# A change to a kernel

A Trainium2 kernel in raw Bass. Each change is traced through the code before it is run; then its result is given, and at the end why.

## The inputs

The reference program's inputs, by name, type and shape:

~~~text
L0_attn_a_x: float32 [8, 256, 128]
L0_attn_a_in_proj_w: float32 [4, 512, 128]
L0_attn_a_conv_w: float32 [4, 256, 4]
L0_attn_a_conv_b: float32 [4, 256]
L0_attn_a_x_proj_w: float32 [4, 40, 256]
L0_attn_a_dt_proj_w: float32 [4, 256, 8]
L0_attn_a_dt_proj_b: float32 [4, 256]
L0_attn_a_A_log: float32 [4, 256, 16]
L0_attn_a_D: float32 [4, 256]
L0_attn_a_out_proj_w: float32 [4, 128, 256]
L0_attn_b_w_qkv: float32 [384, 128]
L0_attn_b_b_qkv: float32 [384]
L0_attn_b_w_proj: float32 [128, 128]
L0_attn_b_b_proj: float32 [128]
L0_attn_b_pos_independent: float32 [32, 2]
L0_ffn_w_gate: float32 [352, 128]
L0_ffn_w_up: float32 [352, 128]
L0_ffn_w_down: float32 [128, 352]
~~~

## The kernel

This version passes the check below. Parts that the changes do not touch are left out, as marked.

~~~python
from contextlib import ExitStack
import numpy as np
import concourse.bass as bass
from concourse import mybir
P = 128
F32 = mybir.dt.float32
BF16 = mybir.dt.bfloat16
U32 = mybir.dt.uint32
ALU = mybir.AluOpType
ACT = mybir.ActivationFunctionType
AX = mybir.AxisListType.X
BATCH, SEQ, DIM = 8, 256, 128
TOKENS = BATCH * SEQ
TILES = TOKENS // P
# ... lines 15 to 23 left out
CH_TILES = 4
CH = CH_TILES * P
CHUNKS = TILES // CH_TILES
# ... lines 27 to 30 left out
HEADS, HD = 16, 8
STRIPS = 4
HGROUPS = HEADS // STRIPS
STRIP = P // STRIPS
ROWS = 2 * HD
SPAN = 3 * P
# ... lines 37 to 42 left out
        self.sem, self.names = sem, names.split()
# ... lines 44 to 47 left out
    def wait(self, eng, step, turn=0):
        eng.wait_ge(self.sem, self.value(step, turn))
def need(eng, sem, value):
    if not isinstance(value, int) or value > 0:
        eng.wait_ge(sem, value)
class Core:
    def __init__(self, nc, ctx):
        self.nc, self.ctx = nc, ctx
        self.resid = self.sb("resid", [P, TILES, DIM])
        self.normed = self.sb("normed", [P, TILES, DIM])
        self.ident = self.sb("ident", [P, P])
# ... lines 59 to 61 left out
        self.rstd = self.sb("rstd", [P, TILES])
# ... lines 63 to 68 left out
        self.acc = ctx.enter_context(nc.psum_tensor("acc", [P, 4 * BANK], F32))
    def sb(self, name, shape, dt=F32, ctx=None):
        return (ctx or self.ctx).enter_context(self.nc.sbuf_tensor(name, shape, dt))
    def sem(self, name):
        return self.ctx.enter_context(self.nc.semaphore(name))
    def steps(self, name, names):
        return Steps(self.sem(name), names)
class LayerNorm:
# ... lines 77 to 80 left out
    def vector(self, v):
# ... lines 82 to 89 left out
        self.dve.wait(v, "moments")
        self.act.wait(v, "rstd")
# ... lines 92 to 95 left out
    def scalar(self, a):
        nc, c = self.core.nc, self.core
        self.dve.wait(a, "moments")
        nc.scalar.activation(c.lnvar[:, :], c.meanvar[:, :, 1], ACT.Ln, bias=c.eps[:, :]).then_inc(self.act.sem, 1)
        self.act.wait(a, "log")
        nc.scalar.activation(c.rstd[:, :], c.lnvar[:, :], ACT.Exp, scale=-0.5).then_inc(self.act.sem, 1)
# ... lines 102 to 105 left out
SG = 4
NSUB = NPAIR * SUBS
HALF = P // 2
CHAN = CONV + 3 + STATE
CB, DTB, DSKIP, ALOG = CONV, CONV + 1, CONV + 2, CONV + 3
# ... lines 111 to 113 left out
class Ring:
    def __init__(self, core, banks):
        self.banks = banks
# ... lines 117 to 122 left out
        for use in self.order:
            counts[self.by_vector(use)] += 1
            self.reader[use] = counts[self.by_vector(use)]
    def plan(self, n):
        def use(kind, m):
            if 0 <= m < NPAIR:
                self.nth[kind, m] = len(self.order)
                self.order.append((kind, m))
# ... lines 131 to 139 left out
    def bank(self, kind, n):
        at = self.nth[kind, n] % 2
        return self.banks[:, at * BANK:(at + 1) * BANK]
    def wait_free(self, t, kind, n):
        at = self.nth[kind, n] - 2
        if at >= 0:
            self.wait_read(t, *self.order[at])
    def wait_filled(self, eng, kind, n):
        eng.wait_ge(self.s_full, self.nth[kind, n] + 1)
    def wait_read(self, eng, kind, n):
        use = (kind, n)
        eng.wait_ge(self.s_dve if self.by_vector(use) else self.s_act, self.reader[use])
def mamba_stage(core, x, w_xi, w_z, w_xp, w_dt, w_out, chan, ident_in, c_rows, diag_rows):
    nc, ident = core.nc, core.ident
    inj = core.acc[:, :].rearrange("p (b n) -> p b n", b=2)
    y = core.ring[:, 0:2 * BANK]
    with ExitStack() as stage:
        def sb(name, shape, dt=F32):
            return core.sb(name, shape, dt, stage)
# ... lines 159 to 186 left out
        sem = core.sem
        s_const, s_set, s_mask = sem("ident_loaded"), sem("pads_set"), sem("mask_set")
        s_x = [sem(f"x{p}_loaded") for p in range(PAIRS)]
        s_w, s_wxi, s_chan = sem("weights_loaded"), sem("in_proj_loaded"), sem("channels_loaded")
        s_taps, s_aexp, s_aneg = sem("tap_diagonals"), sem("a_exp"), sem("a_neg")
        s_stats, s_mom, s_log0, s_rstd, s_norm = (sem(f"mamba_{n}") for n in ("stats", "moments", "logvar", "rstd", "normed"))
# ... lines 193 to 207 left out
        def tiles(p):
# ... lines 209 to 217 left out
        def times_u(eng, unit, n):
# ... lines 219 to 224 left out
            dst = du[:, :, :, :].rearrange("p h e (q j r) -> p (h e) q j r", q=2, j=2)
# ... lines 226 to 228 left out
        with nc.Block(no_gpsimd_drain=True) as block:
            @block.sync
            def _(sp):
                def weights(la):
                    b = la % 2
                    sp.dma_start(wxi[:, b, :], w_xi[la]).then_inc(s_wxi, 16)
                    sp.dma_start(ch[:, b, :, :], chan[la]).then_inc(s_chan, 16)
                    sp.dma_start(wx[:, b, :, :], w_xp[la]).then_inc(s_w, 16)
                    for e in range(2):
                        sp.dma_start(wd[e * HALF:e * HALF + RANK, b, :], w_dt[la]).then_inc(s_w, 16)
                    sp.dma_start(wz[:, b, :], w_z[la]).then_inc(s_w, 16)
                    sp.dma_start(wo[:, b, :, :], w_out[la]).then_inc(s_w, 32)
                def c_store(n):
                    ring.wait_read(sp, "xp", n)
                    for e in range(2):
                        at = e * HALF + C_ROW
                        for q in range(2):
                            dst = c_rows[n % 2, :, e, :].rearrange("s (j q r) -> s q j r", j=2, q=2)[:, q]
                            sp.dma_start(dst, in_time(bc[at:at + STATE, n % 2, :])[:, :, q]).then_inc(s_scr, 16)
                    sp.wait_ge(s_scr, 64 * (n + 1))
                def c_spread(n, g):
                    if n:
                        sp.wait_ge(s_prod, (n - 1) * SUBS + 4 * g + 4)
                    rows = c_rows[n % 2, g * SG:(g + 1) * SG].rearrange("s e t -> s (e t)")
                    sp.dma_start(c_rep[:, g, :, :], rows.unsqueeze(0).broadcast_to([P, SG, PT])).then_inc(s_crep[g], 16)
                def b_store(n):
                    if n >= NPAIR:
                        return
                    ring.wait_read(sp, "bt1", n)
                    if n >= 2:
                        for half in s_bd:
                            sp.wait_ge(half, SG // 2 * (n - 1) * 16)
                    z = diag_rows[n % 2]
                    (row, _), (block, _), (one, _) = z.ap
                    for j in range(2):
                        dst = bass.AP(z.tensor, z.offset + j * HALF * row, [[row + SG * one, HALF], [block, SG * 4], [one, SG]])
                        sp.dma_start(dst, b_t[j * HALF:(j + 1) * HALF, n % 2, :, :]).then_inc(s_diag_rows, 16)
                def diagonals(G):
# ... lines 267 to 269 left out
                    sp.wait_ge(s_diag_rows, 32 * (n + 1))
                    need(sp, s_inj, 4 * (G - 1))
                    sp.dma_start(b_diag[:, G % 2], diag_rows[n % 2, :, 4 * g:4 * g + 4, :]).then_inc(s_bd[G % 2], 16)
                def zero_rows():
                    sp.wait_ge(s_zero, 1)
                    for i in range(2):
                        sp.dma_start(diag_rows[i], prod[:, 0].rearrange("p h s n -> p (h s n)").rearrange("p (a n) -> p a n", n=HALF * SG)).then_inc(s_rows0, 16)
                sp.dma_start(core.resid[:, tiles(0), :], x_t[:, tiles(0), :]).then_inc(s_x[0], 16)
                sp.dma_start(ident[:, :], ident_in).then_inc(s_const, 16)
                weights(0)
                for p in range(1, PAIRS):
                    sp.dma_start(core.resid[:, tiles(p), :], x_t[:, tiles(p), :]).then_inc(s_x[p], 16)
# ... lines 282 to 284 left out
                sp.wait_ge(s_rows0, 32)
# ... lines 286 to 291 left out
                for n in range(NPAIR):
                    diagonals(4 * n + 2)
                    if n + 1 < NPAIR:
                        c_store(n + 1)
                        c_spread(n + 1, 0)
                        if n % PAIRS == 0 and lay(n) + 1 < DEPTH:
                            if n:
                                ring.wait_filled(sp, "out", n - 1)
# ... lines 300 to 307 left out
            def _(t):
# ... lines 309 to 323 left out
                def conv(n, taps):
# ... lines 325 to 329 left out
                    for k in taps:
                        for i in range(2):
                            rows = slice(i * HALF, (i + 1) * HALF)
# ... lines 333 to 396 left out
                def inject(K):
# ... lines 398 to 405 left out
                    for q in range(2):
                        for j in range(2):
                            rows = slice(j * HALF, (j + 1) * HALF)
# ... lines 409 to 412 left out
                def add_states(G, part):
# ... lines 414 to 418 left out
                    for s in (2 * part, 2 * part + 1):
                        for i in range(2):
                            rows = slice(i * HALF, (i + 1) * HALF)
# ... lines 422 to 447 left out
                for n in range(NPAIR):
                    for k in range(SUBS):
                        K = n * SUBS + k
# ... lines 451 to 476 left out
            def _(a):
                def first_norm(p):
                    a.wait_ge(s_mom, p + 1)
                    nc.scalar.activation(core.lnvar[:, tiles(p)], core.meanvar[:, tiles(p), 1], ACT.Ln, bias=core.eps[:, :]).then_inc(s_log0, 1)
                    a.wait_ge(s_log0, p + 1)
                    nc.scalar.activation(core.rstd[:, tiles(p)], core.lnvar[:, tiles(p)], ACT.Exp, scale=-0.5).then_inc(s_rstd, 1)
# ... lines 483 to 500 left out
                def silu_u(n):
                    for h in range(HALVES):
# ... lines 503 to 507 left out
                        nc.scalar.activation(u[:, n % 2, h, :], ring.bank(kind, n), ACT.Silu,
                                             bias=ch[:, lay(n) % 2, h, CB:CB + 1]).then_inc(ring.s_act, 1)
# ... lines 510 to 524 left out
                def read_bt(n):
                    if n >= 2:
                        a.wait_ge(s_diag_rows, 32 * (n - 1))
                    for e in range(2):
                        ring.wait_filled(a, f"bt{e}", n)
                        dst = b_t[:, n % 2].rearrange("p (g a) s -> p g a s", g=SG)[:, :, 2 * e:2 * e + 2, :].rearrange("p g q s -> p q g s")
                        src = ring.bank(f"bt{e}", n)[:, 0:2 * STATE].rearrange("p (q g s) -> p q g s", q=2, s=SG)
                        nc.scalar.activation(dst, src, ACT.Copy).then_inc(ring.s_act, 1)
# ... lines 533 to 540 left out
                def softplus(n):
# ... lines 542 to 544 left out
                    nc.scalar.activation(soft[:, :, :], soft[:, :, :], ACT.Ln, bias=core.one[:, :]).then_inc(s_log, 1)
# ... lines 546 to 598 left out
                for n in range(NPAIR):
                    for k in range(SUBS):
                        K = n * SUBS + k
# ... lines 602 to 628 left out
            def _(v):
# ... lines 630 to 656 left out
                def scans(K):
# ... lines 658 to 660 left out
                    rows = inj[:, K % 2, :].rearrange("p (t s) -> p s t", s=SG)
# ... lines 662 to 672 left out
                def add_out(n):
                    ring.wait_filled(v, "out", n)
                    at = core.resid[:, tiles(n % PAIRS), :].rearrange("p t d -> p (t d)")
                    nc.vector.tensor_tensor(at, at, ring.bank("out", n), ALU.add).then_inc(ring.s_dve, 1)
# ... lines 677 to 679 left out
                nc.vector.tensor_tensor(ident_pair[:, :], ident[:, 0:HALF], ident[:, HALF:P], ALU.add).then_inc(s_mask, 1)
                v.wait_ge(s_mask, 1)
                nc.vector.tensor_copy(mask[:, :, :], ident_pair[:, :].unsqueeze(2).broadcast_to([P, HALF, SG])).then_inc(s_mask, 1)
# ... lines 683 to 688 left out
                for n in range(NPAIR):
                    for k in range(SUBS):
                        K = n * SUBS + k
# ... lines 692 to 704 left out
            def _(p):
# ... lines 706 to 723 left out
                def skip(n, h):
# ... lines 725 to 727 left out
                    nc.gpsimd.tensor_tensor(at, at, u_skip[:, h, :], ALU.add).then_inc(s_skip, 1)
                layer_weights(0)
                for n in range(NPAIR):
                    for k in range(SUBS):
                        K = n * SUBS + k
# ... lines 733 to 742 left out
class Rounder:
    def __init__(self, core, sb, tag, blocks, depth=2):
        self.core, self.blocks, self.depth = core, blocks, depth
        self.peak = sb(f"{tag}_peak", [P, depth, blocks])
# ... lines 747 to 760 left out
    def vector_scales(self, v, src, c):
        nc, i, done = self.core.nc, c % self.depth, self.s_scales
        need(v, self.s_dequant, c - self.depth + 1)
        nc.vector.tensor_reduce(self.peak[:, i, :], src, AX, ALU.max, apply_absolute_value=True).then_inc(done.sem, 1)
        done.wait(v, "max", c)
        nc.vector.tensor_scalar(self.scale[:, i, :], self.peak[:, i, :], 1.0 / 6.0, 1e-12, ALU.mult, ALU.max).then_inc(done.sem, 1)
# ... lines 767 to 788 left out
    def vector_round(self, v, c):
# ... lines 790 to 792 left out
        nc.vector.scalar_tensor_tensor(value, step, HALF_STEP, value, ALU.add, ALU.add).then_inc(self.s_round.sem, 1)
# ... lines 794 to 800 left out
class Weights:
# ... lines 802 to 810 left out
    def load(self, sp):
        sp.dma_start(self.raw[:, :], self.w_ffn).then_inc(self.s_raw, 16)
# ... lines 813 to 820 left out
    def tensor(self, t):
        nc, ring, acc, ident, deq = self.core.nc, self.core.ring, self.core.acc, self.core.ident, self.deq
# ... lines 823 to 838 left out
def ffn_stage(core, tag, w_ffn=None, attention=None):
    nc, ring, acc, ident = core.nc, core.ring, core.acc, core.ident
    core.stage = tag
    with ExitStack() as stage:
        def sb(name, shape, dt=F32):
            return core.sb(f"{tag}_{name}", shape, dt, stage)
# ... lines 845 to 852 left out
        s_stats, s_mom, s_log, s_rstd, s_norm = (core.sem(f"{tag}_{n}") for n in ("stats", "moments", "logvar", "rstd", "normed"))
# ... lines 854 to 859 left out
        def bank(t, n):
            return t[:, n * BANK:(n + 1) * BANK]
# ... lines 862 to 869 left out
        def tiles(c):
            return slice(c * CH_TILES, (c + 1) * CH_TILES)
        with nc.Block(no_gpsimd_drain=True) as block:
# ... lines 873 to 879 left out
            def _(v):
                def moments(c):
                    for i in range(c * CH_TILES, (c + 1) * CH_TILES):
                        last = nc.vector.bn_stats(core.stats[:, i, :], core.resid[:, i, :])
                    last.then_inc(s_stats, 1)
                    v.wait_ge(s_stats, c + 1)
                    for i in range(c * CH_TILES, (c + 1) * CH_TILES):
                        last = nc.vector.bn_aggr(core.meanvar[:, i, :], core.stats[:, i, :])
                    last.then_inc(s_mom, 1)
                def normalise(c):
                    v.wait_ge(s_mom, c + 1)
                    v.wait_ge(s_rstd, c + 1)
                    for i in range(c * CH_TILES, (c + 1) * CH_TILES):
                        last = nc.vector.tensor_scalar(core.normed[:, i, :], core.resid[:, i, :], core.meanvar[:, i, 0:1],
                                                       core.rstd[:, i:i + 1], ALU.subtract, ALU.mult)
                    last.then_inc(s_norm, 1)
# ... lines 896 to 907 left out
                def add(k):
                    v.wait_ge(s_down, k + 1)
                    at = resid_flat[:, k * 2 * P:(k + 1) * 2 * P]
                    nc.vector.tensor_tensor(at, at, down_bank, ALU.add).then_inc(s_add, 1)
# ... lines 912 to 983 left out
            def _(t):
                def turn_x(c):
                    t.wait_ge(qx.s_dequant, c + 1)
                    need(t, s_xTc, c)
                    for i in range(CH_TILES):
                        last = nc.tensor.transpose(ring[:, i * P:(i + 1) * P], xq[:, c % 2, i * P:(i + 1) * P], ident[:, :])
                    last.then_inc(s_xT, 1)
# ... lines 991 to 1031 left out
            def _(a):
                def rstd(c):
                    a.wait_ge(s_mom, c + 1)
                    nc.scalar.activation(core.lnvar[:, tiles(c)], core.meanvar[:, tiles(c), 1], ACT.Ln, bias=core.eps[:, :]).then_inc(s_log, 1)
                    a.wait_ge(s_log, c + 1)
                    nc.scalar.activation(core.rstd[:, tiles(c)], core.lnvar[:, tiles(c)], ACT.Exp, scale=-0.5).then_inc(s_rstd, 1)
                def copy_x(c):
                    a.wait_ge(s_xT, c + 1)
                    need(a, s_gu, (c - 1) * CH_TILES)
                    nc.scalar.activation(xqT[:, c % 2, :], ring[:, 0:CH], ACT.Copy).then_inc(s_xTc, 1)
# ... lines 1042 to 1067 left out
                copy_x(1)
                for k in range(HSTEPS + 3):
# ... lines 1070 to 1073 left out
                    if k + 1 < HSTEPS:
                        gate(k + 1)
                    if k in (2, 4):
                        copy_x(k // 2 + 1)
                    if k >= 3:
                        copy_h(k - 3)
UNITS = BATCH * HEADS // 2
# ... lines 1081 to 1087 stand in the diff
        ring, acc = core.ring, core.acc
        self.space = {"s0": ring[:, 0:2 * BANK], "s1": ring[:, 2 * BANK:4 * BANK], "t0": acc[:, 0:BANK], "t1": acc[:, BANK:2 * BANK],
                      "v": acc[:, 2 * BANK:3 * BANK], "a": acc[:, 3 * BANK:4 * BANK]}
        self.s_full = {n: core.sem(f"att_bank_{n}_filled") for n in self.space}
# ... lines 1092 to 1102 stand in the diff
        self.uses[name] += 1
    def bank(self, kind, n):
        return self.space[self.at[kind, n][0]]
    def wait_free(self, t, kind, n):
        name, nth = self.at[kind, n]
        need(t, self.s_read[name], nth)
    def fill(self, last, kind, n):
        last.then_inc(self.s_full[self.at[kind, n][0]], 1)
    def wait_filled(self, eng, kind, n):
        name, nth = self.at[kind, n]
        eng.wait_ge(self.s_full[name], nth + 1)
    def read(self, last, kind, n):
        last.then_inc(self.s_read[self.at[kind, n][0]], 1)
    def wait_read(self, eng, kind, n):
        name, nth = self.at[kind, n]
        eng.wait_ge(self.s_read[name], nth + 1)
def iteration(u):
    per, at = 2 * GROUPS // CHUNKS, []
    def piece(kind, n, count):
        if 0 <= n < count:
            at.append((kind, n))
    piece("s", u + S_LEAD, UNITS)
# ... lines 1125 to 1143 stand in the diff
    def __init__(self, core, w_qkv, w_p, b_qk, b_v, b_p, pos_q, pos_k, mask_in):
        self.wqkv = core.sb("att_wqkv", [P, 3, DIM])
        self.wp = core.sb("att_wp", [P, DIM])
        self.bqk = core.sb("att_bqk", [P, 2])
        self.bv = core.sb("att_bv", [P, DIM])
        self.bp = core.sb("att_bp", [P, DIM])
        self.mask = core.sb("att_mask", [P, P])
        self.qk = core.sb("att_qk", [P, 2, CHUNKS, HGROUPS, CH_BATCH, SEQ])
        self.pos = [pos_q, pos_k]
        self.s_load = core.sem("att_loaded")
        self.plain = [(self.wqkv[:, :, :], w_qkv), (self.wp[:, :], w_p), (self.bqk[:, :], b_qk),
                      (self.bv[:, :], b_v.unsqueeze(0).broadcast_to([P, DIM])),
                      (self.bp[:, :], b_p.unsqueeze(0).broadcast_to([P, DIM])), (self.mask[:, :], mask_in)]
        assert len(self.plain) + 2 * STRIPS == self.LOADS
    def load(self, sp):
        for dst, src in self.plain:
            sp.dma_start(dst, src).then_inc(self.s_load, 16)
        for a in range(2):
            for j in range(STRIPS):
                count = self.pos[a].shape[1]
                rows = slice(j * STRIP + HD, j * STRIP + HD + count)
                src = self.pos[a][j].unsqueeze(1).broadcast_to([count, CHUNKS, HGROUPS * CH])
                sp.dma_start(self.qk[rows, a].rearrange("p c g b n -> p c (g b n)"), src).then_inc(self.s_load, 16)
    def wait(self, eng):
        eng.wait_ge(self.s_load, self.LOADS * 16)
def attention_stage(core, tiles):
    nc, ident = core.nc, core.ident
    qk = tiles.qk
    with ExitStack() as stage:
        def sb(name, shape, dt=F32):
            return core.sb(f"att_{name}", shape, dt, stage)
# ... lines 1175 to 1181 stand in the diff
        mixed = sb("mixed", [P, 2, SEQ])
        inv = sb("inv", [P, 2, 2, STRIPS])
        ctx = sb("ctx", [P, 2, 2, DIM])
        ctxT = sb("ctxT", [P, SEQ])
# ... lines 1186 to 1192 stand in the diff
        per = 2 * GROUPS // CHUNKS
        def chunk(c):
            return slice(c * CH_TILES, (c + 1) * CH_TILES)
# ... lines 1196 to 1202 stand in the diff
            return ap.rearrange("p h (c n) -> p h c n", n=P)[:, :, 0::2, :]
        with nc.Block(no_gpsimd_drain=True) as block:
            @block.sync
            def _(sp):
                for c in range(CHUNKS):
                    for a, kind in enumerate("qk"):
# ... lines 1209 to 1215 stand in the diff
                    banks.wait_free(t, "x", c)
                    t.wait_ge(s_norm, c + 1)
                    for i in range(CH_TILES):
                        last = nc.tensor.transpose(banks.bank("x", c)[:, i * P:(i + 1) * P], core.normed[:, c * CH_TILES + i, :], ident[:, :])
                    banks.fill(last, "x", c)
                def project(a, c):
                    kind = "qk"[a]
                    banks.wait_free(t, kind, c)
                    banks.wait_read(t, "x", c)
                    banks.fill(nc.tensor.matmul(banks.bank(kind, c), tiles.wqkv[:, a, :], xT[:, :], start=True, stop=True), kind, c)
                def project_v(c):
                    banks.wait_free(t, "v", c)
                    banks.wait_read(t, "x", c)
                    for i in range(CH_TILES):
                        last = nc.tensor.matmul(banks.bank("v", c)[:, i * P:(i + 1) * P], xT[:, i * P:(i + 1) * P], tiles.wqkv[:, 2, :],
                                                start=True, stop=True)
                    banks.fill(last, "v", c)
# ... lines 1233 to 1237 left out
                def score(u, i, tile):
                    b, g, js = where(u)
                    q, k = (qk[strip(js[i]), a, b // CH_BATCH, g, b % CH_BATCH, :] for a in range(2))
                    out = score_bank(u)[:, i, :]
                    if tile == 0:
                        return nc.tensor.matmul(out[:, 0:P], q[:, 0:P], k[:, 0:P], start=False, stop=True, skip_group_check=True)
                    return nc.tensor.matmul(out[:, P:SPAN], q[:, P:], k, start=False, stop=True, skip_group_check=True)
                def score_turned(u, i, tile):
                    b, g, js = where(u)
                    q, k = (qk[strip(js[i]), a, b // CH_BATCH, g, b % CH_BATCH, :] for a in range(2))
                    out = banks.bank(f"t{i}", u)
                    if tile == 0:
                        banks.wait_free(t, f"t{i}", u)
                        nc.tensor.matmul(out[:, 0:SEQ], k[:, 0:P], q, start=True, stop=True)
                    else:
                        banks.fill(nc.tensor.matmul(out[:, SEQ:SPAN], k[:, P:], q[:, P:], start=True, stop=True), f"t{i}", u)
# ... lines 1254 to 1263 stand in the diff
                                last = score(s, i, tile)
                                if (tile, i) == (0, 1):
# ... lines 1266 to 1278 stand in the diff
                    t.wait_ge(s_ones, 1)
                    b, hg = g // HGROUPS, g % HGROUPS
                    banks.wait_read(t, "v", b // CH_BATCH)
                    om = banks.bank("mix", g)
                    for c in range(2):
                        for j in range(STRIPS):
                            rows = slice(j * STRIP, j * STRIP + HD + 1)
                            v = vals[:, 2 * b + c, hg * STRIPS + j, :]
                            pT = probs[:, g % 3, j, :]
                            if c == 0:
                                nc.tensor.matmul(om[rows, 0:SEQ], v, pT[:, 0:SEQ], start=True, stop=False, skip_group_check=True)
                            else:
                                last = nc.tensor.matmul(om[rows, P:SEQ], v, pT[:, SEQ:SPAN], start=False, stop=True, skip_group_check=True)
                    banks.fill(last, "mix", g)
                def turn_mixed(g):
                    banks.wait_free(t, "turn", g)
                    banks.wait_read(t, "mix", g)
                    for c in range(2):
                        last = nc.tensor.transpose(banks.bank("turn", g)[:, c * P:(c + 1) * P], mixed[:, g % 2, c * P:(c + 1) * P], ident[:, :])
                    banks.fill(last, "turn", g)
                def turn_context(b):
                    banks.wait_free(t, "ctx", b)
                    banks.wait_read(t, "turn", HGROUPS * (b + 1) - 1)
                    for c in range(2):
                        last = nc.tensor.transpose(banks.bank("ctx", b)[:, c * P:(c + 1) * P], ctx[:, b % 2, c, :], ident[:, :])
                    banks.fill(last, "ctx", b)
                def project_out(b):
                    banks.wait_free(t, "proj", b)
                    banks.wait_read(t, "ctx", b)
                    for c in range(2):
                        last = nc.tensor.matmul(banks.bank("proj", b)[:, c * P:(c + 1) * P], ctxT[:, c * P:(c + 1) * P], tiles.wp[:, :],
# ... lines 1310 to 1319 stand in the diff
                    both_scores(u + S_LEAD, u)
                    for kind, n in work:
                        if kind == "peak":
                            turn_peaks(n)
                        if kind == "mix":
                            mix(n)
                        if kind == "turn":
                            turn_mixed(n)
                        if kind == "ctx":
# ... lines 1329 to 1340 left out
            def _(v):
                def moments(c):
                    for i in range(c * CH_TILES, (c + 1) * CH_TILES):
                        last = nc.vector.bn_stats(core.stats[:, i, :], core.resid[:, i, :])
                    last.then_inc(s_stats, 1)
                    v.wait_ge(s_stats, c + 1)
                    for i in range(c * CH_TILES, (c + 1) * CH_TILES):
                        last = nc.vector.bn_aggr(core.meanvar[:, i, :], core.stats[:, i, :])
                    last.then_inc(s_mom, 1)
                def normalise(c):
                    v.wait_ge(s_mom, c + 1)
                    v.wait_ge(s_rstd, c + 1)
                    for i in range(c * CH_TILES, (c + 1) * CH_TILES):
                        last = nc.vector.tensor_scalar(core.normed[:, i, :], core.resid[:, i, :], core.meanvar[:, i, 0:1],
                                                       core.rstd[:, i:i + 1], ALU.subtract, ALU.mult)
                    last.then_inc(s_norm, 1)
                def values(c):
                    banks.wait_filled(v, "v", c)
                    dst = vals[:, chunk(c), :, 0:HD]
                    src = banks.bank("v", c).rearrange("p (t h d) -> p t h d", t=CH_TILES, d=HD)
                    bias = tiles.bv[:, :].rearrange("p (h d) -> p h d", d=HD).unsqueeze(1).broadcast_to([P, CH_TILES, HEADS, HD])
# ... lines 1362 to 1379 stand in the diff
                    if b >= 2:
                        banks.wait_filled(v, "ctx", b - 2)
                    src = banks.bank("turn", g)[:, 0:SEQ].rearrange("p (c j r) -> p c j r", c=2, j=STRIPS)
                    nc.vector.reciprocal(inv[:, g % 2], src[:, :, :, HD]).then_inc(s_inv, 1)
                    v.wait_ge(s_inv, g + 1)
                    dst = ctx[:, b % 2, :, hg * STRIP:(hg + 1) * STRIP].rearrange("p c (j d) -> p c j d", d=HD)
                    scale = inv[:, g % 2].unsqueeze(3).broadcast_to([P, 2, STRIPS, HD])
                    banks.read(nc.vector.tensor_tensor(dst, src[:, :, :, 0:HD], scale, ALU.mult), "turn", g)
                def add_out(b):
                    banks.wait_filled(v, "proj", b)
                    v.wait_ge(s_bias, b // CH_BATCH + 1)
                    at = core.resid[:, 2 * b:2 * b + 2, :].rearrange("p c d -> p (c d)")
# ... lines 1392 to 1407 stand in the diff
                    for kind, n in work:
                        if kind == "turn":
                            normalise_heads(n)
                        if kind == "proj":
# ... lines 1412 to 1419 stand in the diff
                def causal(u):
                    g, js = u // 2, where(u)[2]
                    banks.wait_read(p, "t0", u)
                    banks.wait_read(p, "t1", u)
                    at = probs[:, g % 3, js[0]:js[1] + 1, :].rearrange("p h (c n) -> p (h c) n", n=2 * P)[:, :, 0:P]
                    nc.gpsimd.affine_select(at, at, [[0, 4], [1, P]], ALU.is_ge, zero, base=0, channel_multiplier=-1).then_inc(s_causal, 1)
                def out_bias(c):
                    p.wait_ge(s_norm, c + 1)
                    at = core.resid[:, chunk(c), :]
                    nc.gpsimd.tensor_tensor(at, at, tiles.bp[:, :].unsqueeze(1).broadcast_to([P, CH_TILES, DIM]), ALU.add).then_inc(s_bias, 1)
                nc.gpsimd.memset(npk[:, :, :, :], 0.0).then_inc(s_npk, 1)
                nc.gpsimd.memset(vals[:, :, :, HD:HD + 1], 1.0).then_inc(s_ones, 1)
# ... lines 1432 to 1442 stand in the diff
                    a.wait_ge(s_mom, c + 1)
                    nc.scalar.activation(core.lnvar[:, chunk(c)], core.meanvar[:, chunk(c), 1], ACT.Ln, bias=core.eps[:, :]).then_inc(s_log, 1)
                    a.wait_ge(s_log, c + 1)
                    nc.scalar.activation(core.rstd[:, chunk(c)], core.lnvar[:, chunk(c)], ACT.Exp, scale=-0.5).then_inc(s_rstd, 1)
                def copy_x(c):
                    banks.wait_filled(a, "x", c)
                    if c:
                        banks.wait_filled(a, "v", c - 1)
                    banks.read(nc.scalar.activation(xT[:, :], banks.bank("x", c), ACT.Copy), "x", c)
# ... lines 1452 to 1459 stand in the diff
                        banks.wait_filled(a, "mix", g - 3)
                    for i in range(2):
                        banks.wait_filled(a, f"t{i}", u)
                        banks.read(nc.scalar.activation(probs[:, g % 3, js[i], 0:SPAN], banks.bank(f"t{i}", u)[:, 0:SPAN], ACT.Exp, scale=SCALE),
                                   f"t{i}", u)
                def copy_mixed(g):
                    banks.wait_filled(a, "mix", g)
                    if g >= 2:
                        banks.wait_filled(a, "turn", g - 2)
                    banks.read(nc.scalar.activation(mixed[:, g % 2, :], banks.bank("mix", g)[:, 0:SEQ], ACT.Copy), "mix", g)
                def copy_context(b):
                    banks.wait_filled(a, "ctx", b)
                    if b:
                        banks.wait_filled(a, "proj", b - 1)
                    banks.read(nc.scalar.activation(ctxT[:, :], banks.bank("ctx", b)[:, 0:SEQ], ACT.Copy), "ctx", b)
# ... lines 1475 to 1488 stand in the diff
                        if kind == "x":
                            copy_x(n)
                        if kind == "q":
                            add_bias(0, n)
                        if kind == "k":
                            add_bias(1, n)
                        if kind == "ctx":
                            copy_context(n)
def build(nc, x, w_xi, w_z, w_xp, w_dt, w_out, chan, ident_in, w_ffn, w_qkv, w_p, b_qk, b_v, b_p, pos_q, pos_k, mask_in, out, stages=4):
    with ExitStack() as ctx:
        core = Core(nc, ctx)
        c_rows = nc.dram_tensor("c_rows", (2, STATE, 2, SEQ), F32, kind="Internal").ap()
        diag_rows = nc.dram_tensor("diag_rows", (2, P, SG * 4, HALF * SG), F32, kind="Internal").ap()
        mamba_stage(core, x, w_xi, w_z, w_xp, w_dt, w_out, chan, ident_in, c_rows, diag_rows)
        tiles = AttentionTiles(core, w_qkv, w_p, b_qk, b_v, b_p, pos_q, pos_k, mask_in)
# ... lines 1504 to 1510 left out
def store_stage(core, out):
    s_out = core.sem("output_stored")
    with core.nc.Block() as block:
        @block.sync
        def _(sp):
            sp.dma_start(out.rearrange("b (c p) d -> p (b c) d", p=P), core.resid[:, :, :]).then_inc(s_out, 16)
            sp.wait_ge(s_out, 16)
# ... lines 1518 to 1541 left out
def attention_arrays(w_qkv, b_qkv, w_proj, b_proj, pos_independent):
# ... lines 1543 to 1545 left out
    bq, bk, bv = b_qkv.reshape(3, DIM)
# ... lines 1547 to 1551 left out
    at = np.arange(SEQ)[None, :] * freqs[:active, None].astype(np.float32).astype(np.float64)
    pairs = pos_independent.reshape(HEADS // 2, HD)
    pos = np.zeros((2, STRIPS, STRIP - HD, HGROUPS, SEQ), np.float32)
    for h in range(HEADS):
        j, g = h % STRIPS, h // STRIPS
        if h < HEADS // 2:
            t = at[h * per_head:(h + 1) * per_head]
            pos[0, j, 0:per_head, g] = (np.cos(t) + np.sin(t)) / SCALE
            pos[0, j, per_head:HD, g] = (np.sin(t) - np.cos(t)) / SCALE
            pos[1, j, 0:per_head, g] = np.cos(t)
            pos[1, j, per_head:HD, g] = np.sin(t)
# ... lines 1563 to 1575 stand in the diff
def kernel(**inputs):
    from concourse import bacc
    from concourse.bass_utils import run_bass_kernel_spmd
    w = {k: np.asarray(v) for k, v in inputs.items()}
    a, b = (lambda name: w["L0_attn_a_" + name]), (lambda name: w["L0_attn_b_" + name])
    arrays = {"x": np.ascontiguousarray(a("x"))}
    arrays |= mamba_arrays(a("in_proj_w"), a("conv_w"), a("conv_b"), a("x_proj_w"), a("dt_proj_w"), a("dt_proj_b"),
                           a("A_log"), a("D"), a("out_proj_w"))
    arrays |= ffn_array(w["L0_ffn_w_gate"], w["L0_ffn_w_up"], w["L0_ffn_w_down"])
    arrays |= attention_arrays(b("w_qkv"), b("b_qkv"), b("w_proj"), b("b_proj"), b("pos_independent"))
    nc = bacc.Bacc("TRN2", target_bir_lowering=False, num_devices=1)
    aps = {n: nc.dram_tensor(f"in_{n}", v.shape, mybir.dt.from_np(v.dtype), kind="ExternalInput").ap() for n, v in arrays.items()}
    out = nc.dram_tensor("out", (BATCH, SEQ, DIM), F32, kind="ExternalOutput").ap()
# ... lines 1589 to 1591 left out
~~~

## The check

Each version is built for the chip and then run in the instruction-level simulator with its race detector on. The run must end, and the outputs must be finite and agree with the reference within bounds. A version can fail by a data race, a semaphore race, a deadlock, NaN or inf, wrong values, a read of memory that it has not written, or a refusal by the build. The simulator fills memory that was never written with NaN and refuses most reads of bytes that still belong to an earlier tile.

## Change 1, to the kernel above

~~~diff
--- before.py
+++ after.py
@@ -1081,7 +1081,8 @@
 GROUPS = UNITS // 2
 CH_BATCH = CH // SEQ
 MAX_ROW = 2 * HD
-S_LEAD, PV_LAG, TURN_LAG, OUT_LAG = 3, 3, 4, 12
+S_LEAD, PV_LAG, TURN_LAG, OUT_LAG = 9, 3, 4, 12
+EARLY = 3
 ITERATIONS = range(-S_LEAD, UNITS + 6)
 class Banks:
     def __init__(self, core):
@@ -1092,11 +1093,13 @@
         self.s_read = {n: core.sem(f"att_bank_{n}_read") for n in self.space}
         self.uses = {n: 0 for n in self.space}
         self.at = {}
-        self.use("a", "x", 0), self.use("t0", "q", 0), self.use("t1", "k", 0), self.use("v", "v", 0)
+        for c in range(EARLY - 1):
+            self.use("a", "x", c), self.use("t0", "q", c), self.use("t1", "k", c), self.use("v", "v", c)
         for u in ITERATIONS:
             for kind, n in iteration(u):
+                q, k = ("t0", "t1") if n < EARLY else ("a", "a")
                 name = {"s": f"s{n % 2}", "t0": "t0", "t1": "t1", "peak": "v", "turn": "v", "proj": "v", "v": "v",
-                        "mix": "a", "x": "a", "q": "a", "k": "a", "ctx": "a"}[kind]
+                        "mix": "a", "x": "a", "q": q, "k": k, "ctx": "a"}[kind]
                 self.use(name, kind, n)
     def use(self, name, kind, n):
         self.at[kind, n] = (name, self.uses[name])
@@ -1125,19 +1128,22 @@
     piece("t0", u, UNITS)
     piece("t1", u, UNITS)
     if u % 2:
-        piece("peak", (u + 1) // 2, GROUPS)
+        if (u + 1) % 8 == 0:
+            piece("peak", (u + 1) // 8, BATCH)
         piece("mix", (u - PV_LAG) // 2, GROUPS)
         if (u - OUT_LAG - 1) % 8 == 0:
             piece("proj", (u - OUT_LAG - 1) // 8, BATCH)
-        if 0 <= u and u % per == 9:
-            piece("v", u // per + 1, CHUNKS)
+        if u >= 0 and u % per == 9:
+            piece("v", u // per + EARLY, CHUNKS)
     else:
         piece("turn", (u - TURN_LAG) // 2, GROUPS)
         if (u - OUT_LAG) % 8 == 0:
             piece("ctx", (u - OUT_LAG) // 8, BATCH)
         for kind, when in (("x", 2), ("q", 6), ("k", 8)):
-            if 0 <= u and u % per == when:
-                piece(kind, u // per + 1, CHUNKS)
+            if u >= 0 and u % per == when:
+                piece(kind, u // per + EARLY, CHUNKS)
+    if -S_LEAD < u <= 4 - S_LEAD:
+        piece("xqkv"[u + S_LEAD - 1], EARLY - 1, CHUNKS)
     return at
 class AttentionTiles:
     LOADS = 6 + 2 * STRIPS
@@ -1175,7 +1181,7 @@
         ident_b = sb("ident_b", [P, P], BF16)
         mask_b = sb("mask_b", [P, 2, P], BF16)
         xT = sb("xT", [P, CH])
-        dense = sb("dense", [P, 2, CH])
+        dense = sb("dense", [P, 2, 2, CH])
         vals = sb("v", [P, TILES, HEADS, HD + 1])
         npk = sb("npk", [P, 2, 2, P])
         probs = sb("probs", [P, 3, STRIPS, BANK])
@@ -1186,7 +1192,7 @@
         sem = core.sem
         s_ones, s_npk, s_maskb = sem("att_ones_set"), sem("att_npk_set"), sem("att_mask_cast")
         s_stats, s_mom, s_log, s_rstd, s_norm = (sem(f"att_{n}") for n in ("stats", "moments", "logvar", "rstd", "normed"))
-        s_strip = sem("att_strips_loaded")
+        s_strip = [sem(f"att_strips_{n}_loaded") for n in ("even", "odd")]
         s_bias = sem("att_out_bias_added")
         s_causal, s_inv = sem("att_causal"), sem("att_inverse")
         banks = Banks(core)
@@ -1196,7 +1202,7 @@
         def where(u):
             return u // 8, u // 2 % HGROUPS, [2 * (u % 2), 2 * (u % 2) + 1]
         def strip(j):
-            return slice(j * STRIP, j * STRIP + MAX_ROW + 1)
+            return slice(j * STRIP, j * STRIP + MAX_ROW + HGROUPS)
         def score_bank(u):
             return banks.bank("s", u).rearrange("p (h n) -> p h n", h=2)
         def diagonal(ap):
@@ -1209,7 +1215,7 @@
                         banks.wait_read(sp, kind, c)
                         for j in range(STRIPS):
                             dst = qk[j * STRIP:j * STRIP + HD, a, c].rearrange("p g b n -> p g (b n)")
-                            sp.dma_start(dst, dense[j * STRIP:(j + 1) * STRIP, a, :]).then_inc(s_strip, 16)
+                            sp.dma_start(dst, dense[j * STRIP:(j + 1) * STRIP, c % 2, a, :]).then_inc(s_strip[c % 2], 16)
             @block.tensor
             def _(t):
                 def turn_x(c):
@@ -1254,10 +1260,11 @@
                 def both_scores(s, u):
                     scored, turned = 0 <= s < UNITS, 0 <= u < UNITS
                     if scored:
-                        t.wait_ge(s_strip, 2 * STRIPS * 16 * (s // per + 1))
+                        c = s // per
+                        t.wait_ge(s_strip[c % 2], 2 * STRIPS * 16 * (c // 2 + 1))
                         mask_scores(s)
                     if turned:
-                        banks.wait_read(t, "peak", u // 2)
+                        banks.wait_read(t, "peak", u // 8)
                     for tile in (1, 0):
                         for i in range(2):
                             if scored:
@@ -1266,13 +1273,13 @@
                                     banks.fill(last, "s", s)
                             if turned:
                                 score_turned(u, i, 1 - tile)
-                def turn_peaks(g):
-                    banks.wait_free(t, "peak", g)
-                    banks.wait_read(t, "s", 2 * g)
-                    banks.wait_read(t, "s", 2 * g + 1)
+                def turn_peaks(b):
+                    banks.wait_free(t, "peak", b)
+                    banks.wait_read(t, "s", 8 * b + 6)
+                    banks.wait_read(t, "s", 8 * b + 7)
                     for c in range(2):
-                        last = nc.tensor.transpose(banks.bank("peak", g)[:, c * P:(c + 1) * P], npk[:, g % 2, c, :], ident[:, :])
-                    banks.fill(last, "peak", g)
+                        last = nc.tensor.transpose(banks.bank("peak", b)[:, c * P:(c + 1) * P], npk[:, b % 2, c, :], ident[:, :])
+                    banks.fill(last, "peak", b)
                 def mix(g):
                     banks.wait_free(t, "mix", g)
                     t.wait_ge(s_causal, 2 * g + 2)
@@ -1310,10 +1317,11 @@
                                                 start=True, stop=True)
                     banks.fill(last, "proj", b)
                 tiles.wait(t)
-                turn_x(0)
-                project(0, 0)
-                project(1, 0)
-                project_v(0)
+                for c in range(EARLY - 1):
+                    turn_x(c)
+                    project(0, c)
+                    project(1, c)
+                    project_v(c)
                 t.wait_ge(s_maskb, 2)
                 for u in ITERATIONS:
                     work = iteration(u)
@@ -1362,18 +1370,18 @@
                     banks.read(nc.vector.tensor_tensor(dst, src, bias, ALU.add), "v", c)
                 def peaks(u):
                     b, hg, js = where(u)
-                    g, at = u // 2, slice(js[0] * STRIP + MAX_ROW, js[1] * STRIP + MAX_ROW + 1, STRIP)
+                    at = slice(js[0] * STRIP + MAX_ROW + hg, js[1] * STRIP + MAX_ROW + hg + 1, STRIP)
                     banks.wait_filled(v, "s", u)
-                    if g >= 2:
-                        banks.wait_filled(v, "peak", g - 2)
-                    nc.vector.tensor_reduce(npk[:, g % 2, 0, at], score_bank(u)[:, :, 0:P], AX, ALU.max, negate=True)
-                    last = nc.vector.tensor_reduce(npk[:, g % 2, 1, at], score_bank(u)[:, :, P:SPAN], AX, ALU.max, negate=True)
+                    if b >= 2:
+                        banks.wait_filled(v, "peak", b - 2)
+                    nc.vector.tensor_reduce(npk[:, b % 2, 0, at], score_bank(u)[:, :, 0:P], AX, ALU.max, negate=True)
+                    last = nc.vector.tensor_reduce(npk[:, b % 2, 1, at], score_bank(u)[:, :, P:SPAN], AX, ALU.max, negate=True)
                     banks.read(last, "s", u)
-                def add_row(g):
-                    b, hg = g // HGROUPS, g % HGROUPS
-                    banks.wait_filled(v, "peak", g)
-                    q = qk[:, 0, b // CH_BATCH, hg, b % CH_BATCH, :]
-                    banks.read(nc.vector.tensor_tensor(q, q, banks.bank("peak", g)[:, 0:SEQ], ALU.add), "peak", g)
+                def add_rows(b):
+                    banks.wait_filled(v, "peak", b)
+                    q = qk[:, 0, b // CH_BATCH, :, b % CH_BATCH, :]
+                    rows = banks.bank("peak", b)[:, 0:SEQ].unsqueeze(1).broadcast_to([P, HGROUPS, SEQ])
+                    banks.read(nc.vector.tensor_tensor(q, q, rows, ALU.add), "peak", b)
                 def normalise_heads(g):
                     b, hg = g // HGROUPS, g % HGROUPS
                     banks.wait_filled(v, "turn", g)
@@ -1392,16 +1400,24 @@
                     banks.read(nc.vector.tensor_tensor(at, at, banks.bank("proj", b)[:, 0:SEQ], ALU.add), "proj", b)
                 moments(0)
                 normalise(0)
+                for c in range(1, EARLY):
+                    moments(c)
+                normalise(1)
                 tiles.wait(v)
                 values(0)
+                for c in range(2, EARLY):
+                    normalise(c)
+                for c in range(1, EARLY - 1):
+                    values(c)
                 v.wait_ge(s_npk, 1)
                 for u in ITERATIONS:
                     work = iteration(u)
+                    ahead = u // per + EARLY
                     for kind, n in work:
                         if kind == "peak":
-                            add_row(n)
-                    if 0 <= u and u % per == 2 and u // per + 1 < CHUNKS:
-                        normalise(u // per + 1)
+                            add_rows(n)
+                    if 0 <= u and u % per == 2 and ahead < CHUNKS:
+                        normalise(ahead)
                     for kind, n in work:
                         if kind == "s":
                             peaks(n)
@@ -1412,8 +1428,8 @@
                             add_out(n)
                         if kind == "v":
                             values(n)
-                    if 0 <= u and u % per == 0 and u // per + 1 < CHUNKS:
-                        moments(u // per + 1)
+                    if 0 <= u and u % per == 0 and ahead < CHUNKS:
+                        moments(ahead)
             @block.gpsimd
             def _(p):
                 zero = p.to_reg(0.0)
@@ -1432,11 +1448,12 @@
                 tiles.wait(p)
                 nc.gpsimd.tensor_copy(ident_b[:, :], ident[:, :]).then_inc(s_maskb, 1)
                 nc.gpsimd.tensor_copy(mask_b[:, :, :], tiles.mask[:, :].unsqueeze(1).broadcast_to([P, 2, P])).then_inc(s_maskb, 1)
-                out_bias(0)
+                for c in range(EARLY):
+                    out_bias(c)
                 for u in range(UNITS):
                     causal(u)
-                    if u % per == 3 and u // per + 1 < CHUNKS:
-                        out_bias(u // per + 1)
+                    if u % per == 3 and u // per + EARLY < CHUNKS:
+                        out_bias(u // per + EARLY)
             @block.scalar
             def _(a):
                 def rstd(c):
@@ -1452,8 +1469,8 @@
                 def add_bias(m, c):
                     kind = ("q", "k")[m]
                     banks.wait_filled(a, kind, c)
-                    need(a, s_strip, 2 * STRIPS * 16 * c)
-                    banks.read(nc.scalar.activation(dense[:, m, :], banks.bank(kind, c), ACT.Identity, bias=tiles.bqk[:, m:m + 1]), kind, c)
+                    need(a, s_strip[c % 2], 2 * STRIPS * 16 * (c // 2))
+                    banks.read(nc.scalar.activation(dense[:, c % 2, m, :], banks.bank(kind, c), ACT.Identity, bias=tiles.bqk[:, m:m + 1]), kind, c)
                 def exps(u):
                     g, js = u // 2, where(u)[2]
                     if g >= 3:
@@ -1475,14 +1492,21 @@
                 nc.scalar.preload_act_table_set(EXP_LOG)
                 rstd(0)
                 copy_x(0)
+                rstd(1)
                 tiles.wait(a)
                 add_bias(0, 0)
                 add_bias(1, 0)
+                for c in range(2, EARLY):
+                    rstd(c)
+                for c in range(1, EARLY - 1):
+                    copy_x(c)
+                    add_bias(0, c)
+                    add_bias(1, c)
                 for u in ITERATIONS:
                     if 0 <= u < UNITS:
                         exps(u)
-                    if 0 <= u and u % per == 1 and u // per + 1 < CHUNKS:
-                        rstd(u // per + 1)
+                    if 0 <= u and u % per == 1 and u // per + EARLY < CHUNKS:
+                        rstd(u // per + EARLY)
                     for kind, n in iteration(u):
                         if kind == "mix":
                             copy_mixed(n)
@@ -1563,13 +1587,13 @@
         else:
             pos[0, j, 0:HD, g] = pairs[h - HEADS // 2][:, None]
             pos[1, j, 0:HD, g] = 1.0 / SCALE
-        pos[1, j, HD, g] = 1.0
+        pos[1, j, HD + g, g] = 1.0
     pos = np.ascontiguousarray(np.broadcast_to(pos[..., None, :], (*pos.shape[:-1], CH_BATCH, SEQ))).reshape(2, STRIPS, STRIP - HD, -1)
     return {
         "w_qkv": np.ascontiguousarray(np.stack([by_strip(wq).T, by_strip(wk).T, wv.T], axis=1)),
         "w_p": np.ascontiguousarray(w_proj.T),
         "b_qk": np.concatenate([by_strip(bq), by_strip(bk)], axis=1),
-        "b_v": bv, "b_p": b_proj, "pos_q": pos[0], "pos_k": np.ascontiguousarray(pos[1, :, 0:HD + 1]),
+        "b_v": bv, "b_p": b_proj, "pos_q": pos[0], "pos_k": np.ascontiguousarray(pos[1, :, 0:HD + HGROUPS]),
         "mask_in": np.where(np.tri(P, dtype=bool), 0, NEG).astype(np.float32),
         "ident_in": np.eye(P, dtype=np.float32),
     }
~~~

### Trace

1. The diff, in order.
   - Constants: `S_LEAD` 3→9, new `EARLY = 3`; `ITERATIONS` becomes range(-9, 70).
   - `Banks`: chunks 0 and 1 are pre-registered on a, t0, t1, v; q/k use t0/t1 when n < 3, otherwise a.
   - `iteration`: one peak per batch; x/q/k/v use chunk `u // per + EARLY`; chunk 2 goes at u = -8..-5.
   - `dense` becomes [P,2,2,CH]; `s_strip` becomes two semaphores; `strip` reads 20 rows.
   - Tensor: new strip wait, peak wait `u // 8`, `turn_peaks(b)`, a prelude of two chunks.
   - Vector: `peaks` columns shifted by hg, `add_rows(b)`, prelude order, `ahead`.
   - GpSimd: three early `out_bias`. Scalar: `add_bias` slots and prelude order.
   - Host: `pos[1, j, HD + g, g]`, pos_k of 12 rows.

2. Constants: UNITS = 64, GROUPS = 32, CHUNKS = 4, CH_BATCH = 2, per = 16. With EARLY = 3, x comes at u=2 for chunk 3 and at u=18 for chunk 4, which `piece` drops. q3 is at u=6, k3 at 8, v3 at 9. Chunk 2: `"xqkv"[u + S_LEAD - 1]` at u=-8 gives x, at -7 q, at -6 k, at -5 v. Chunks 0 and 1 are the prelude. Each chunk appears exactly once.

3. Does bank numbering match issue order? The tensor prelude runs x, q, k, v for c=0 then c=1, as the registration loop does per bank. Bank t0 holds q0, q1, q2 (u=-7), then t0 of unit 0 at u=0. Bank a holds x0, x1, x2 (-8), x3 (2), mix0 (3), mix1 (5), q3 (6), mix2 (7), k3 (8). Bank v holds v0, v1, v2 (-5), peak0 (-1), turn0 (4), turn1 (6), peak1 (7), turn2 (8), v3 (9). The tensor dispatch of x/q/k/v inside the loop falls in left-out lines. Every printed reader keeps one engine per bank: Scalar for a, t0, t1; Vector for v, s0, s1. So each `s_read` count has one source.

4. Can a strip wait be met by the wrong DMA? Each chunk makes 8 DMAs, 128 counts. Chunk 2 shares `s_strip[0]` with chunk 0. SP issues chunk 2 only after `banks.wait_read(sp, kind, c)`, and `add_bias(0, 2)` first does `need(a, s_strip[c % 2], 2 * STRIPS * 16 * (c // 2))`, that is 128. So all of chunk 0 has landed before any chunk 2 increment. The Trainium skill's DMA page says that two in-flight DMAs on one semaphore may fill each other's count; here any mix lies within a chunk, and every wait is for the whole 128 or 256. Chunks 1 and 3 behave alike on `s_strip[1]`. The same need protects `dense[:, c % 2]` from being overwritten while SP still reads it.

5. Does the prelude hang? Vector: moments 0, normalise 0, moments 1 and 2, normalise 1, values 0, normalise 2, values 1. Scalar: rstd 0, copy_x 0, rstd 1, add_bias 0/0 and 1/0, rstd 2, copy_x 1, add_bias for chunk 1. normalise 1 needs rstd 1, behind copy_x 0, which needs turn_x(0) and s_norm 1. turn_x(1) needs s_norm 2, posted before values(0). rstd 2 needs s_mom 3, posted before normalise 1. normalise 2 needs rstd 2, which waits only on projections of chunk 0. project_v(1) needs values(0). copy_x(1) overwrites `xT` after `banks.wait_filled(a, "v", c - 1)`, and q0/k0 matmuls precede v0 on the tensor queue, whose matmuls complete in order. No cycle.

6. Early trips. At u=-9 the tensor waits `s_strip[0]` ≥ 128 and issues s=0. At u=-8, turn_x(2) needs s_norm 3, done in Vector's prelude. At u=-7, q2 waits for q1's read. At u=-5, project_v(2) waits for values(1), and Vector reaches values(2) after peaks(4). At u=-1 the tensor scores s=8 (bank s0, needing s=6 read at Vector's u=-3), then `turn_peaks(0)` waits for s 6 and 7, read at u=-3 and -2. Vector at u=-1 takes `add_rows(0)` first, which needs only that transpose. Then u=0 turned scores wait for `peak` 0. This closes without a cycle.

7. Middle trips. Vector u=0 ends with moments(3); Scalar u=1 does exps(1) then rstd(3); Vector u=2 normalises 3; tensor u=2 turns x3. exps(1) needs tensor u=1, whose score 10 needs s=8 read at Vector u=-1. No edge returns to Vector u=2. At u=7, tensor score 16 wants `s_strip[1]` ≥ 128 and s=14 (Vector u=5), then peak1 wants turn1 read (Vector u=6); Vector u=7 waits for peak1. At u=8, k3 waits for mix2's read by Scalar at u=7. At u=39, score 48 wants `s_strip[1]` ≥ 256; q3 and k3 were issued at u=6 and 8. Last: u=55 does peak 7 after scores 62 and 63 were read at u=54; u=56..63 use it.

8. Are the folded rows correct? `peaks` writes columns j*32+16+hg, which after transpose become those partitions. `add_rows` adds all of them into each of the four q groups. k holds 1 only at row `HD + g` of the loaded block, partition j*32+16+g, for group g. So foreign groups' rows are multiplied by zero, and the own row adds its negative maximum. `strip` ends at j*32+20; q rows 8..31 come from 24 pos rows, k rows 8..19 from 12. The highest `at` stop is 96+16+3+1 = 116, inside 128.

9. Are the bytes written first? `npk` is zeroed and Vector waits `s_npk`; all 16 used columns are renewed by units 8b..8b+7. Batch b=2 rewrites slot 0 from s=16 after `banks.wait_filled(v, "peak", b - 2)`. `add_rows` reads q rows of all partitions; `tiles.wait(v)` covers pos, and strips reach Vector through the tensor's strip wait and the peak fill.

10. Does `add_rows(b)` race with scores? It writes `qk[:, 0, b // CH_BATCH, :, b % CH_BATCH, :]`, four runs of 256 at step 512. At u=-1 onward the tensor scores batch 1, whose runs lie between these, so the bytes are disjoint. Scores of batch b itself finished before their reads, which gate `turn_peaks(b)`. Turned scores of b wait for the peak read. Nothing printed suggests a checker that used bounding ranges.

11. Is the new operand legal? `add_rows` has one SBUF input and one PSUM input, [P,4,256] with a zero-step broadcast, and an fp32 SBUF output. The Trainium skill's PSUM page allows at most one PSUM tensor input on VectorE. The score matmuls have K=20 in a 32-row strip.

12. Residual: `out_bias(c)` waits s_norm c+1, so normalise(c) has read that chunk; `add_out` waits `b // CH_BATCH + 1`, and s_bias rises in chunk order. out_bias(3) at u=3 follows normalise(3) at Vector u=2. `dense` grows by 4 KiB a partition, and one semaphore is added; the full totals cannot be formed from the print.

13. No fault was found. The riskiest new access is `add_rows` over four groups next to scoring of the following batch, closed by disjoint batch runs and `banks.wait_read(t, "peak", u // 8)`. The remaining doubt is allocation and left-out dispatch lines. The forecast is a pass.

Verdict before the run: it passes the check (chance of passing: 88 in 100).

### Result

The version passed the check. It also gave the right result on a Trainium2 chip.

## Why change 1 passed

A near version failed with a semaphore race:

~~~text
SemaphoreRace: PE (I-10128) waits for semaphore $192 att_strips_loaded >= 128, which can be met by SP (I-10052) (incremented it to 16), SP (I-10053) (incremented it to 32), SP (I-10054) (incremented it to 48), SP (I-10055) (incremented it to 64), SP (I-10057) (incremented it to 80), SP (I-10058) (incremented it to 96), SP (I-10059) (incremented it to 112), SP (I-10060) (incremented it to 128) and also by SP (I-10053) (incremented it to 32), SP (I-10054) (incremented it to 48), SP (I-10055) (incremented it to 64), SP (I-10057) (incremented it to 80), SP (I-10058) (incremented it to 96), SP (I-10059) (incremented it to 112), SP (I-10060) (incremented it to 128), SP (I-10062) (incremented it to [cut]
~~~

From that version to this one:

~~~diff
--- before.py
+++ after.py
@@ -1193,5 +1193,5 @@
         s_ones, s_npk, s_maskb = sem("att_ones_set"), sem("att_npk_set"), sem("att_mask_cast")
         s_stats, s_mom, s_log, s_rstd, s_norm = (sem(f"att_{n}") for n in ("stats", "moments", "logvar", "rstd", "normed"))
-        s_strip = sem("att_strips_loaded")
+        s_strip = [sem(f"att_strips_{n}_loaded") for n in ("even", "odd")]
         s_bias = sem("att_out_bias_added")
         s_causal, s_inv = sem("att_causal"), sem("att_inverse")
@@ -1216,5 +1216,5 @@
                         for j in range(STRIPS):
                             dst = qk[j * STRIP:j * STRIP + HD, a, c].rearrange("p g b n -> p g (b n)")
-                            sp.dma_start(dst, dense[j * STRIP:(j + 1) * STRIP, c % 2, a, :]).then_inc(s_strip, 16)
+                            sp.dma_start(dst, dense[j * STRIP:(j + 1) * STRIP, c % 2, a, :]).then_inc(s_strip[c % 2], 16)
             @block.tensor
             def _(t):
@@ -1261,5 +1261,6 @@
                     scored, turned = 0 <= s < UNITS, 0 <= u < UNITS
                     if scored:
-                        t.wait_ge(s_strip, 2 * STRIPS * 16 * (s // per + 1))
+                        c = s // per
+                        t.wait_ge(s_strip[c % 2], 2 * STRIPS * 16 * (c // 2 + 1))
                         mask_scores(s)
                     if turned:
@@ -1469,5 +1470,5 @@
                     kind = ("q", "k")[m]
                     banks.wait_filled(a, kind, c)
-                    need(a, s_strip, 2 * STRIPS * 16 * (c - 1))
+                    need(a, s_strip[c % 2], 2 * STRIPS * 16 * (c // 2))
                     banks.read(nc.scalar.activation(dense[:, c % 2, m, :], banks.bank(kind, c), ACT.Identity, bias=tiles.bqk[:, m:m + 1]), kind, c)
                 def exps(u):
~~~

The easiest place to break was the strip semaphore. The two-slot `dense` buffer lets chunk c+1's strip DMAs start while chunk c's are still in flight.

The near version kept one `s_strip` and gated `add_bias` with `128 * (c - 1)`, which is 0 for c = 1. So chunk 1's DMAs could add to the count while chunk 0's were unfinished. The message shows `att_strips_loaded >= 128` met by eight DMAs, I-10052 to I-10055 and I-10057 to I-10060. It was also met without I-10052 but with I-10062, likely chunk 1's first. The Tensor engine could then score before a chunk 0 strip had landed. That rule comes from the message. The Trainium skill's DMA page states the same hazard and advises one semaphore per in-flight slot.

Here `then_inc(s_strip[c % 2], 16)` keeps neighbouring chunks apart. Chunks 0 and 2 share a semaphore, but `need(a, s_strip[c % 2], 2 * STRIPS * 16 * (c // 2))` makes Scalar wait for 128 before `add_bias(0, 2)`. SP's `banks.wait_read(sp, kind, c)` then holds chunk 2's DMAs until that read. So only chunk 0's eight DMAs can meet 128, and 256 needs all sixteen even-chunk DMAs. Odd chunks follow the same pattern.

The trace in hindsight. Step 4 decided it: it tied the 128 and 256 counts to whole chunks and named the `need` that separates chunks 0 and 2. In the near version 128 does not stand for a whole chunk, because chunks 0 and 1 share one semaphore there and its `add_bias` for chunk 1 does not wait for chunk 0's DMAs.

Step 7 is false where it says "scores 62 and 63 were read at u=54". Since `piece("s", u + S_LEAD, UNITS)` has a lead of 9, score 62 is read at u = 53 and score 63 at u = 54. The ordering still holds.

Step 3 leaned on left-out tensor dispatch lines, and step 12 could not form the space total. The pass settles both.

To carry over. When a buffer read or filled by DMAs gains a second slot, both slots' DMAs can be in flight together and a wait counts only one slot's DMAs, check that the completion semaphore is split per slot, and that a slot's next DMAs cannot start until its full previous count has been waited for.
